# A change to a kernel

A Trainium2 kernel in Tile. Each change is traced through the code before it is run; then its result is given, and at the end why.

## The inputs

From the reference program:

~~~python
kernel_name = 'mk_perceiver_d2_seqx_r4_c8f04e'
~~~

The reference program's inputs, by name, type and shape:

~~~text
x: float32 [2, 256, 256]
ctx_1024: float32 [2, 4096, 256]
mask_1x1xSxS2_ik0: int32 [1, 1, 256, 4096]
L0_attn_W_DQ: float32 [256, 32]
L0_attn_b_DQ: float32 [32]
L0_attn_W_UQ: float32 [32, 1024]
L0_attn_b_UQ: float32 [1024]
L0_attn_W_DKV: float32 [256, 32]
L0_attn_b_DKV: float32 [32]
L0_attn_W_UK: float32 [32, 1024]
L0_attn_b_UK: float32 [1024]
L0_attn_W_UV: float32 [32, 1024]
L0_attn_b_UV: float32 [1024]
L0_attn_W_QR: float32 [32, 256]
L0_attn_b_QR: float32 [256]
L0_attn_W_KR: float32 [256, 32]
L0_attn_b_KR: float32 [32]
L0_attn_W_O: float32 [1024, 256]
L0_attn_b_O: float32 [256]
L0_ffn_gate_w: float32 [8, 256]
L0_ffn_we_gate: float32 [8, 256, 688]
L0_ffn_we_up: float32 [8, 256, 688]
L0_ffn_we_down: float32 [8, 688, 256]
L0_ffn_sw_gate: float32 [256, 688]
L0_ffn_sw_up: float32 [256, 688]
L0_ffn_sw_down: float32 [688, 256]
L1_xattn_w_out: float32 [256, 256]
L1_xattn_b_out: float32 [256]
L1_attn_Wq: float32 [256, 256]
L1_attn_bq: float32 [256]
L1_attn_Wk: float32 [256, 256]
L1_attn_bk: float32 [256]
L1_attn_Wv: float32 [256, 256]
L1_attn_bv: float32 [256]
L1_ffn_sim_matrix: float32 [256, 16]
L1_ffn_gates: float32 [16]
L1_ffn_q_proj: float32 [16, 256, 64]
L1_ffn_k_proj: float32 [16, 256, 64]
L1_ffn_v_proj: float32 [16, 256, 64]
L1_ffn_o_proj: float32 [16, 64, 256]
~~~

## The kernel

This version passes the check below. Parts that the changes do not touch are left out, as marked.

~~~python
import math
from contextlib import ExitStack
import concourse.bass as bass
import concourse.tile as tile
from concourse import mybir
from concourse.masks import make_identity
from concourse._compat import with_exitstack
F32 = mybir.dt.float32
BF16 = mybir.dt.bfloat16
I32 = mybir.dt.int32
AF = mybir.ActivationFunctionType
ALU = mybir.AluOpType
AX = mybir.AxisListType
PSUM = bass.MemoryType.PSUM
P = 128
B, S, D = 2, 256, 256
NT = 4
S2 = 4096
NKC = S2 // P
NEG = -1e20
@with_exitstack
def tile_perceiver(ctx: ExitStack, tc: tile.TileContext, t):
    nc = tc.nc
    def pool(es, name, bufs, space=None):
        kw = {} if space is None else {"space": space}
        return es.enter_context(tc.tile_pool(name=name, bufs=bufs, **kw))
# ... lines 27 to 30 left out
    def evac(out, in_):
        turn[0] ^= 1
        if turn[0]:
            nc.vector.tensor_copy(out, in_)
        else:
            nc.scalar.copy(out, in_)
    def bcast(ap, n):
        return ap.unsqueeze(len(ap.shape)).to_broadcast(list(ap.shape) + [n])
    x = cst.tile([P, NT, D], F32, name="x")
    xn = cst.tile([P, NT, D], F32, name="xn")
    xnT = cst.tile([P, 2, NT * P], F32, name="xnT")
    nc.sync.dma_start(x, t["x"].rearrange("b (q p) d -> p (b q) d", p=P))
    V = big.tile([P, B * NKC, 16 * 17 + 16], F32, name="V")
# ... lines 44 to 47 left out
    ident = cst.tile([P, P], F32, name="ident")
    make_identity(nc, ident)
    identb = cst.tile([P, P], BF16, name="identb")
    nc.vector.tensor_copy(identb, ident)
    eps = cst.tile([P, 1], F32, name="eps")
    nc.gpsimd.memset(eps, 1e-5)
    ones = cst.tile([P, P], F32, name="ones")
    nc.gpsimd.memset(ones, 1.0)
    upper = cst.tile([P, P], F32, name="upper")
# ... lines 57 to 60 left out
    falling = cst.tile([P, 16], F32, name="falling")
    nc.gpsimd.iota(falling, pattern=[[-1, 16]], base=16, channel_multiplier=0, allow_small_or_imprecise_dtypes=True)
    stack = cst.tile([P, 32], F32, name="stack")
    for g in range(4):
        nc.gpsimd.tensor_copy(stack[32 * g : 32 * g + 32, :], ident[32 * g : 32 * g + 32, 32 * g : 32 * g + 32])
    mvc = cst.tile([P, NT, 2], F32, name="mvc")
    mvd = cst.tile([P, NT, 2], F32, name="mvd")
    gw = cst.tile([P, 2, 8], F32, name="gw")
    ready = cst.tile([P, 1], F32, name="ready")
    def get_ready(func):
        tc.keep_in_program_order(nc.scalar.activation(ready, eps, func))
    def layernorm_stats(mv, sm, tt):
        st = sm.tile([P, 6], F32, name="st", bufs=2)
        nc.vector.bn_stats(st, x[:, tt, :])
        nc.vector.bn_aggr(mv[:, tt, :], st)
    def layernorm_T(es, tag, scale_rows=None, mv=None, then=None, between=None, turn=None):
        sm = pool(es, f"ln_{tag}", 1)
        pt, name = turn or (pool(es, f"lnp_{tag}", 2, PSUM), "ps_t")
        if mv is None:
            mv = sm.tile([P, NT, 2], F32, name="mv")
            for tt in range(NT):
                layernorm_stats(mv, sm, tt)
        rstd = sm.tile([P, NT], F32, name="rstd")
        rooted = nc.scalar.activation(rstd, mv[:, :, 1], AF.Sqrt, bias=eps)
        if then is not None:
            get_ready(then)
        nc.vector.reciprocal(rstd, rstd)
        if scale_rows is not None:
            nc.vector.tensor_mul(
                rstd.rearrange("p (b q) -> p b q", q=2), rstd.rearrange("p (b q) -> p b q", q=2),
                scale_rows.unsqueeze(1).to_broadcast([P, 2, 2]),
            )
        for tt in range(NT):
            nc.vector.tensor_scalar(
                xn[:, tt, :], x[:, tt, :], mv[:, tt, 0:1], rstd[:, tt : tt + 1],
                op0=ALU.subtract, op1=ALU.mult,
            )
        if between is not None:
            between()
        transpose_tokens(pt, xnT, xn, name)
        return rooted
    def transpose_tokens(pt, dst, src, name="ps_t"):
        for k in range(2):
            ps = pt.tile([P, NT * P], F32, name=name)
            for tt in range(NT):
                nc.tensor.transpose(
                    ps[:, tt * P : (tt + 1) * P], src[:, tt, k * P : (k + 1) * P], ident
                )
            evac(dst[:, k, :], ps)
    def chosen_two(sm, vals, n, tag, far):
        rank = falling[:, 0:n].unsqueeze(1).to_broadcast([P, NT, n])
        top = sm.tile([P, NT], F32, name=f"top{tag}")
        both = sm.tile([P, 2, NT, n], F32, name=f"sel{tag}")
        sel = [both[:, i] for i in range(2)]
        rest = sm.tile([P, NT, n], F32, name=f"rest{tag}")
        for i, v in enumerate((vals, rest)):
            s = sel[i]
            nc.vector.reduce_max(top, v, axis=AX.X)
            nc.vector.tensor_tensor(s, v, bcast(top, n), ALU.is_equal)
            nc.vector.tensor_tensor(s, s, rank, ALU.mult)
            nc.vector.reduce_max(top, s, axis=AX.X)
            nc.vector.tensor_tensor(s, s, bcast(top, n), ALU.is_equal)
            if i == 0:
                nc.vector.scalar_tensor_tensor(rest, s, -far, vals, op0=ALU.mult, op1=ALU.add)
        return both
    maskN = big.tile([P, 2, S2], BF16, name="maskN")
    maskA = big.tile([P, 8, S], BF16, name="maskA")
    maskM = big.tile([P, 24, S], I32, name="maskM")
    anyq = big.tile([P, 2], F32, name="anyq")
    anyb = big.tile([P, S], BF16, name="anyb")
    def step_tiles(s):
        return (2 - 2 * (s % 2), 3 - 2 * (s % 2)), s // 2
    added_tiles = sorted(step_tiles(s)[0][0] * 8 + 2 * step_tiles(s)[1] for s in (1, 3, 5, 7))
    by_vector = [step_tiles(6)[0][0] * 8 + 2 * step_tiles(6)[1]]
    ADDED = {kt: 2 * n for n, kt in enumerate(added_tiles)}
    KEPT = {kt: 2 * n for n, kt in enumerate(k for k in range(0, NKC, 2) if k not in ADDED)}
    TILES, ALWAYS = 15, 9
    dr = pool(ctx, "dram", 1, bass.MemoryType.DRAM)
    xnd = dr.tile([NT * P, D], F32, name="xnd")
    eod = dr.tile([TILES * P, D], F32, name="eod")
    onesd = dr.tile([8, P], F32, name="onesd")
    zerosd = dr.tile([4, 64], F32, name="zerosd")
    maxd = dr.tile([32, S], F32, name="maxd")
    nc.scalar.dma_start(onesd, ones[0:8, :])
    pad = cst.tile([P, 2, 32], F32, name="pad")
# ... lines 146 to 149 left out
    with ExitStack() as es:
# ... lines 151 to 153 left out
        FB = 1024
        def load_ctx(e, fb):
            ct = ctp.tile([P, 2, FB], F32, name="ct")
            nc.sync.dma_start(
                ct, t["ctxT"][e].rearrange("(k p) f -> p k f", p=P)[:, :, fb * FB : (fb + 1) * FB]
            )
            n0 = e * NKC + fb * (FB // P)
            cn = ctp.tile([P, FB // P, D], F32, name="cn")
            nc.sync.dma_start(
                cn,
                t["ctx"][e, fb * FB : (fb + 1) * FB, :].rearrange("(n p) d -> p n d", p=P),
# ... lines 165 to 172 left out
        pp = pool(es, "ph", 3, PSUM)
        pa = pool(es, "pacc", 2, PSUM)
        w1 = wm.tile([P, 2, 2, 97], F32, name="w1")
        nc.vector.memset(w1, 0.0)
        b1 = wm.tile([97, 2], F32, name="b1")
        nc.vector.memset(b1, 0.0)
        for j, at, n in ((0, 0, "DQ"), (0, 64, "DQ"), (1, 0, "DKV"), (1, 64, "KR")):
# ... lines 180 to 186 left out
        wO = wt.tile([P, 8, D], F32, name="wO")
        nc.gpsimd.dma_start(wO, t["L0_attn_W_O"].rearrange("(h p) c -> p h c", p=P))
        wup = wt.tile([33, 3, 1024], F32, name="wup")
        for j, n in enumerate(("UQ", "UK", "UV")):
            nc.gpsimd.dma_start(wup[0:32, j, :], t[f"L0_attn_W_{n}"])
            nc.gpsimd.dma_start(wup[32:33, j, :], t[f"L0_attn_b_{n}"].unsqueeze(0))
        wqr = wt.tile([33, 256], F32, name="wqr")
        nc.gpsimd.dma_start(wqr[0:32, :], t["L0_attn_W_QR"])
        nc.gpsimd.dma_start(wqr[32:33, :], t["L0_attn_b_QR"].unsqueeze(0))
        up = wt.tile([P, 3, 8, 64], F32, name="up")
# ... lines 197 to 201 left out
        M = wm.tile([96, 8, 64], F32, name="M")
        nc.vector.memset(M, 0.0)
        N4 = wm.tile([P, 2, D], F32, name="N4")
        bO = wm.tile([P, D], F32, name="bO")
        nc.gpsimd.dma_start(bO, t["L0_attn_b_O"].partition_broadcast(P))
        with nc.allow_non_contiguous_dma(reason="small"):
            nc.gpsimd.dma_start(gw, t["gate_wT"].rearrange("(k p) e -> p k e", p=P))
        def factor(j):
            pv = pp.tile([P, 2, D], F32, name="ph").rearrange("p a b -> p (a b)").rearrange("p (h c) -> p h c", c=64)
            for h in range(8):
                nc.tensor.transpose(pv[:, h, 0:33], wup[:, j, h * P : (h + 1) * P], ident[0:33, 0:33])
            nc.scalar.copy(up[:, j, :, 0:33], pv[:, :, 0:33])
        def mla_weights():
            for j in range(1, 3):
                factor(j)
            pm = pp.tile([P, 2, D], F32, name="ph")
# ... lines 218 to 229 left out
            pn = pp.tile([P, 2, D], F32, name="ph")
# ... lines 231 to 237 left out
        def mla_bias():
            pb = pp.tile([P, 2, D], F32, name="ph")
# ... lines 240 to 245 left out
            rows = ctp.tile([P, 2, FB], F32, name="ct")[:, 0, 0:D]
            nc.scalar.copy(rows, pb[:, 0, :])
            pb = pp.tile([P, 2, D], F32, name="ph")
            nc.tensor.matmul(pb[:, 0, :], lhsT=ones, rhs=rows, start=True, stop=True)
            nc.vector.tensor_add(bO, pb[:, 0, :], bO)
        anyp = mp.tile([P, 2, 8], F32, name="anyp")
        def mask_part(i, pp):
            if i < 16:
                qb, c = i // 8, i % 8
                mi = mp.tile([P, 512], I32, name="mi", bufs=2)
                nc.scalar.dma_start(mi, t["mask"][0, 0, qb * P : (qb + 1) * P, c * 512 : (c + 1) * 512])
                dst = maskN[:, qb, c * 512 : (c + 1) * 512]
                nc.vector.tensor_scalar(dst, mi, 0.0, NEG, op0=ALU.is_equal, op1=ALU.mult)
                nc.vector.reduce_max(anyp[:, qb, c : c + 1], dst, axis=AX.X)
            elif i == 16:
                nc.vector.reduce_max(anyq, anyp, axis=AX.X)
                nc.vector.tensor_scalar(anyq, anyq, NEG / 2, None, op0=ALU.is_gt)
                rows = mp.tile([P, 2, P], F32, name="anyrows")
                nc.vector.tensor_copy(rows, bcast(anyq, P))
                pq = pp.tile([P, 2, D], F32, name="ph")
# ... lines 266 to 271 left out
            else:
                kt = 2 * (i - 17)
                mi = mp.tile([P, 512], I32, name="mi", bufs=2)
                v = mi.rearrange("p (n q) -> p n q", q=S)
                nc.scalar.dma_start(v, t["maskT"][kt * P : (kt + 2) * P, :].rearrange("(n p) q -> p n q", p=P))
                rows = anyb.unsqueeze(1).to_broadcast([P, 2, S])
                if kt in ADDED:
                    dst = maskA[:, ADDED[kt] : ADDED[kt] + 2, :]
                    nc.vector.scalar_tensor_tensor(dst, v, 0.0, rows, op0=ALU.is_equal, op1=ALU.mult)
                    nc.vector.tensor_scalar(dst, dst, NEG, None, op0=ALU.mult)
                else:
                    dst = maskM[:, KEPT[kt] : KEPT[kt] + 2, :]
                    nc.vector.scalar_tensor_tensor(dst, v, 0.0, rows, op0=ALU.is_equal, op1=ALU.mult)
                    nc.vector.tensor_scalar(dst, dst, -1.0, 1.0, op0=ALU.mult, op1=ALU.add)
        def columns(s):
            return 17 + min(16, max(0, (3 * (s - 20) + 1) // 2))
        pairs = [(e, fc) for e in range(B) for fc in range(0, NKC, 2)]
        acc = {}
        def second(e, fc, g, cn):
            for j in range(2):
                for qb in range(2):
                    nc.tensor.matmul(
# ... lines 294 to 296 left out
                        start=(fc + j == 0),
                        stop=(fc + j == NKC - 1),
                    )
            if fc + 2 == NKC:
                for qb in range(2):
                    xs = x[:, e * 2 + qb, :]
                    nc.vector.tensor_add(xs, acc[e][qb], xs)
        waiting = None
        for e, fc in pairs:
            fb = fc // 8
            if fc % 8 == 0:
                nxt = (e, fb + 1) if fb + 1 < 4 else (e + 1, 0)
                if nxt[0] < B:
                    cts[nxt] = load_ctx(*nxt)
            if fc == 0:
                acc[e] = [pa.tile([P, D], F32, name=f"acc{qb}") for qb in range(2)]
            ct, cn = cts[(e, fb)]
            ph = pp.tile([P, 2, D], F32, name="ph")
# ... lines 315 to 321 left out
            g = gp.tile([P, 2, D], F32, name="g")
# ... lines 323 to 326 left out
            s = e * 16 + fc // 2
            with tc.issue_after(gelu.ins):
                for i in (s,) if s < 16 else (16,) if s == 19 else range(columns(s), columns(s + 1)):
                    mask_part(i, pp)
        second(*waiting)
        get_ready(AF.Sqrt)
        factor(0)
        layernorm_T(es, "b", then=AF.Exp, between=mla_weights, turn=(pp, "ph"))
        mla_bias()
    with ExitStack() as es:
# ... lines 337 to 342 left out
        scale = 1.0 / math.sqrt(128 + 32)
        cq = wk.tile([P, NT * P], F32, name="cq")
        ck_ = wk.tile([P, NT * P], F32, name="ck_")
        nc.gpsimd.memset(cq[96:128, :], 0.0)
        for j, (dst, m) in enumerate(((ck_, 96), (cq, 97))):
            jj = 1 - j
            pc = p_sc.tile([P, 512], F32, name="sc")
# ... lines 350 to 354 left out
        ckv = wk.tile([P, NT, 32], F32, name="ckv")
        G = wk.tile([P, 4, NT * P], F32, name="G")
        def keys_of(p):
            pg = p_sc.tile([P, 512], F32, name="sc")
            for j in range(2):
                nc.tensor.matmul(
                    pg[64 * j : 64 * j + 64, :], lhsT=M[:, 2 * p + j, :], rhs=ck_[0:96, :], start=True, stop=True
                )
            nc.vector.tensor_scalar_mul(G[:, p, :], pg, scale)
        def tokens_of_latents():
            pk = p_j.tile([P, D], F32, name="pj")[:, 0:P].rearrange("p (n c) -> p n c", c=32)
            for tt in range(NT):
                nc.tensor.transpose(pk[:, tt, :], ck_[0:32, tt * P : (tt + 1) * P], ident[0:32, 0:32])
            nc.vector.tensor_copy(ckv, pk)
        def scores(b, p):
            scs = [p_sc.tile([P, 2, S], F32, name="sc") for _ in range(2)]
# ... lines 371 to 378 left out
            for j in range(2):
                sc = scs[j]
                mx = wk2.tile([P, 2], F32, name="mx", bufs=4)
                nc.vector.tensor_reduce(mx, sc, axis=AX.X, op=ALU.max, negate=True)
                pr = wk2.tile([P, 2, S], F32, name="pr", bufs=6)
                den = wk2.tile([P, 2], F32, name="den", bufs=4)
# ... lines 385 to 393 left out
        uT = wk.tile([P, B, 2, S], F32, name="uT")
        def turned_probs(prs):
            prTs = []
            for j in range(2):
                pT = p_t.tile([P, 2, S], F32, name="pT")
# ... lines 399 to 403 left out
                prT = wk2.tile([P, 2, S], F32, name="prT", bufs=8)
# ... lines 405 to 407 left out
        def values(b, grp, prTs):
            pu = p_u.tile([P, S], F32, name="pu")
            for kb in range(2):
                for j in (3, 0, 1, 2):
                    nc.tensor.matmul(
                        pu[32 * j : 32 * j + 32, :], lhsT=ckv[:, 2 * b + kb, :], rhs=prTs[j][:, kb, :],
                        start=(kb == 0), stop=(kb == 1),
                    )
            nc.vector.tensor_copy(uT[:, b, grp, :], pu)
        def project_out(b):
            for qb in range(2):
                tt = b * 2 + qb
                px = p_j.tile([P, D], F32, name="pj")
                for grp in range(2):
                    nc.tensor.matmul(
                        px, lhsT=uT[:, b, grp, qb * P : (qb + 1) * P], rhs=N4[:, grp, :],
                        start=(grp == 0), stop=(grp == 1),
                    )
                nc.vector.tensor_add(x[:, tt, :], px, x[:, tt, :])
                layernorm_stats(mvc, wk, tt)
# ... lines 428 to 432 left out
        def finish_pair(b, p, prs):
            prTs, turned = turned_probs(prs)
            four.extend(prTs)
            if p % 2:
                with tc.issue_after(turned.ins):
                    values(b, p // 2, four)
                four.clear()
                if p == 3:
                    project_out(b)
# ... lines 442 to 454 left out
    with ExitStack() as es:
        wp = pool(es, "moe_w", 2)
        DF = 688
        NC6 = 6
        size = [P] * 5 + [DF - 5 * P]
        def load_expert(e, into=None):
# ... lines 461 to 466 left out
            wg, wu, wd = into or (
                wp.tile([P, 2, DF], F32, name="wg"), wp.tile([P, 2, DF], F32, name="wu"),
                wp.tile([P, NC6, D], F32, name="wd"),
# ... lines 470 to 479 left out
        sm = pool(es, "moe_s", 1)
# ... lines 481 to 483 left out
        steps = sm.tile([P, 4], F32, name="steps")
        nc.gpsimd.iota(steps, pattern=[[P, 4]], base=0, channel_multiplier=0, allow_small_or_imprecise_dtypes=True)
        place = sm.tile([P, P], F32, name="place")
        nc.gpsimd.iota(place, pattern=[[1, P]], base=1, channel_multiplier=0, allow_small_or_imprecise_dtypes=True)
        tiles = sm.tile([P, TILES], F32, name="tiles")
        nc.gpsimd.iota(tiles, pattern=[[1, TILES]], base=0, channel_multiplier=0, allow_small_or_imprecise_dtypes=True)
        token = sm.tile([P, NT], F32, name="token")
        nc.gpsimd.iota(token, pattern=[[P, NT]], base=0, channel_multiplier=1, allow_small_or_imprecise_dtypes=True)
        upto = sm.tile([P, 8, 8], F32, name="upto")
# ... lines 493 to 496 left out
        def token_tile(tt):
            return [xnT[:, k, tt * P : (tt + 1) * P] for k in range(2)]
        def up(xT, w):
            wg, wu, _ = w
            ga = ps.tile([P, 512], F32, name="ga")
            gb = ps.tile([P, 512], F32, name="gb")
            ua = ps.tile([P, 512], F32, name="ua")
# ... lines 504 to 506 left out
            h = hp.tile([P, DF], F32, name="h")
# ... lines 508 to 513 left out
        def turned(h):
            pT = ps.tile([P, 8, P], F32, name="pT")
            for c in range(NC6):
                m = size[c]
                nc.tensor.transpose(pT[0:m, c, :], h[:, c * P : c * P + m], ident)
            hT = hp.tile([P, NC6, P], F32, name="hT")
            nc.scalar.copy(hT[:, 0:4, :], pT[:, 0:4, :])
            nc.vector.tensor_copy(hT[:, 4, :], pT[:, 4, :])
            turned_last[0] = nc.vector.tensor_copy(hT[0 : size[5], 5, :], pT[0 : size[5], 5, :])
            return hT
        def down(hT, w):
            py = ps.tile([P, D], F32, name="py")
            for c in range(NC6):
                m = size[c]
                nc.tensor.matmul(py, lhsT=hT[0:m, c, :], rhs=w[2][0:m, c, :], start=(c == 0), stop=(c == NC6 - 1))
            return py
        def gathered(j, xg=None):
            xg = hp.tile([P, D], F32, name="xg") if xg is None else xg
            nc.gpsimd.indirect_dma_start(
                out=xg, out_offset=None, in_=xnd,
                in_offset=bass.IndirectOffsetOnAxis(ap=slot_token[:, j : j + 1], axis=0),
            )
            return xg
        def slot_tile(xg):
            px = ps2.tile([P, D], F32, name="px")
            for k in range(2):
                nc.tensor.transpose(px[:, k * P : (k + 1) * P], xg[:, k * P : (k + 1) * P], ident)
            xT = hp.tile([P, 2, P], F32, name="xT")
            nc.vector.tensor_copy(xT, px.rearrange("p (k q) -> p k q", k=2))
            return [xT[:, k, :] for k in range(2)]
        def keep(j, py):
            eo = hp.tile([P, D], F32, name="eo")
            nc.scalar.copy(eo, py)
            nc.scalar.dma_start(eod[j * P : (j + 1) * P, :], eo)
        def add_shared(tt, py):
            nc.vector.tensor_add(x[:, tt, :], py, x[:, tt, :])
        pl = ps2.tile([P, D], F32, name="px")[:, 0 : NT * 8].rearrange("p (n e) -> p n e", e=8)
# ... lines 551 to 556 left out
        prob = sm.tile([P, NT, 8], F32, name="prob")
        red = sm.tile([P, NT], F32, name="red")
# ... lines 559 to 564 left out
        two = chosen_two(sm, prob, 8, "moe", 4.0)
        chosen = sm.tile([P, NT, 8], F32, name="chosen")
# ... lines 567 to 569 left out
        pc = ps2.tile([P, D], F32, name="px")[:, 0:64].rearrange("p (a n e) -> p a n e", a=2, e=8)
# ... lines 571 to 573 left out
        before = sm.tile([P, NT + 1, 8], F32, name="before")
# ... lines 575 to 577 left out
        more = sm.tile([P, 8, 4], F32, name="more")
# ... lines 579 to 581 left out
        count = sm.tile([P, 8], F32, name="count")
        nc.vector.reduce_sum(count, more, axis=AX.X)
        sums = sm.tile([P, 8, 8], F32, name="sums")
        nc.vector.tensor_tensor(sums, upto, count.unsqueeze(1).to_broadcast([P, 8, 8]), ALU.mult)
        end = sm.tile([P, 8], F32, name="end")
        nc.vector.reduce_sum(end, sums, axis=AX.X)
        past = sm.tile([1, TILES, 8], F32, name="past")
# ... lines 589 to 591 left out
        which = sm.tile([1, TILES + 1], F32, name="which")
# ... lines 593 to 595 left out
        whichi = sm.tile([1, TILES + 1], I32, name="whichi")
        nc.vector.tensor_copy(whichi, which)
        rank = sm.tile([P, NT, 8], F32, name="rank")
        nc.vector.tensor_add(rank, pc[:, 1], before[:, 0:NT, :])
        part = sm.tile([P, 2, NT, 8], F32, name="part")
        nc.vector.tensor_tensor(part, two, rank.unsqueeze(1).to_broadcast([P, 2, NT, 8]), ALU.mult)
        rk = sm.tile([P, 2, NT], F32, name="rk")
# ... lines 603 to 607 left out
        tl = sm.tile([P, 2, NT], F32, name="tl")
        nc.vector.reduce_sum(tl, part, axis=AX.X)
        over = sm.tile([P, 2, NT, 3], F32, name="over")
# ... lines 611 to 613 left out
        dv = sm.tile([P, 2, NT], F32, name="dv")
# ... lines 615 to 617 left out
        inplace = sm.tile([P, 2, NT, P], F32, name="inplace")
        intile = sm.tile([P, 2, NT, TILES], F32, name="intile")
# ... lines 620 to 628 left out
        pt = ps2.tile([P, D], F32, name="px")[:, 0:TILES]
# ... lines 630 to 635 left out
        slot_token = sm.tile([P, TILES], I32, name="slot_token")
        nc.vector.tensor_copy(slot_token, pt)
        nc.vector.scalar_tensor_tensor(tl, tl, float(P), rk, op0=ALU.mult, op1=ALU.add)
        slot = sm.tile([P, 2, NT], I32, name="slot")
        nc.vector.tensor_scalar_add(slot, tl, -1.0)
        def expert_of(j):
            return nc.values_load(
                whichi[0:1, j : j + 1], engines=[mybir.EngineType.SP], min_val=0, max_val=7,
                skip_runtime_bounds_check_because="a sum of eight comparisons, at most seven by the minimum",
            )
# ... lines 646 to 656 left out
        def rest(j):
            with tc.If(n_tiles > j):
                load_expert(expert_of(j), shared)
                xg = hp.tile([P, D], F32, name="xgr", bufs=1)
                xT = slot_tile(gathered(j, xg))
                keep(j, down(turned(up(xT, shared)), shared))
                if j + 1 < TILES:
                    rest(j + 1)
# ... lines 665 to 671 left out
        G = {}
        for n, u in enumerate(work):
# ... lines 674 to 702 left out
            if u == ("e", 3):
                nc.vector.tensor_tensor(part, two, prob.unsqueeze(1).to_broadcast([P, 2, NT, 8]), ALU.mult)
                cw = sm.tile([P, 2, NT], F32, name="cw")
# ... lines 706 to 710 left out
            if u == ("e", ALWAYS - 1):
                for tt in range(NT):
                    for i in range(2):
                        G[tt, i] = hp.tile([P, D], F32, name="G", bufs=8)
# ... lines 715 to 719 left out
    wh = last.enter_context(tc.tile_pool(name="ha_w", bufs=1, side="right"))
    wq = wh.tile([P, 3, 2, D], F32, name="wq")
    bq = wh.tile([P, 3, 2], F32, name="bq")
    dft = wh.tile([P, 2, D], F32, name="dft")
    gates = wh.tile([P, 16], F32, name="gates")
    sig = wh.tile([P, 16], F32, name="sig")
    with ExitStack() as es:
        kp = pool(es, "xk", 1)
        sm = pool(es, "xa", 2)
        wk = pool(es, "xa1", 1)
        UNITS = [(b, h) for b in range(B) for h in range(16)]
        KEYS = 5
        kbuf = []
        for i in range(KEYS):
            kbuf.append(kp.tile([P, 1024], F32, name=f"keys{i}"))
        def load_keys(u):
            if u >= len(UNITS):
                return
            b, h = UNITS[u]
            for g in range(4):
                nc.sync.dma_start(
                    kbuf[u % KEYS][32 * g : 32 * g + 16, :],
                    t["ctxT"][b, 16 * h : 16 * h + 16, g * 1024 : (g + 1) * 1024],
                )
        def set_ones(i, queues):
            for g in range(4):
                queues[g % len(queues)].dma_start(
                    kbuf[i][32 * g + 16 : 32 * g + 32, :],
                    onesd.rearrange("a b -> (a b)").unsqueeze(0).to_broadcast([16, 1024]),
                )
# ... lines 750 to 752 left out
        wo = wk.tile([P, 2, D], F32, name="wo")
        nc.sync.dma_start(wo, t["w_outT"].rearrange("(k p) c -> p k c", p=P))
        bo = wk.tile([P, D], F32, name="bo")
        nc.gpsimd.dma_start(bo, t["L1_xattn_b_out"].partition_broadcast(P))
        QN = 5
        q0 = wk.tile([P, QN, S], F32, name="q0")
# ... lines 759 to 785 left out
        p_e = pool(es, "xa_e", 3, PSUM)
        p_a = pool(es, "xa_a", 1, PSUM)
        pa = p_a.tile([P, S], F32, name="pav")
        ao = xn
        LEAD = 12
        mxs = {}
        nc.vector.tensor_copy(pad[:, :, 0:16], xn[:, 0:2, 0:16])
        pt = p_e.tile([P, 512], F32, name="pe")[:, 0:S]
# ... lines 794 to 800 left out
        def max_mms(i):
            u, s = divmod(i, 8)
            b, h = UNITS[u]
            qb, c, gp = s // 4, (s // 2) % 2, s % 2
            if s == 3:
                load_keys(u + 2)
                load_queries(u + 2, (nc.sync,))
            if s == 0:
                mxs[u] = sm.tile([P, 2, 4], F32, name="mx", bufs=3)
            pm = p_s.tile([P, 2, 512], F32, name="pm")
            for j in range(2):
                g = 2 * gp + j
                nc.tensor.matmul(
                    pm[:, j, :], lhsT=q0[32 * g : 32 * g + 32, u % QN, qb * P : (qb + 1) * P],
                    rhs=kbuf[u % KEYS][32 * g : 32 * g + 32, c * 512 : (c + 1) * 512], start=True, stop=True,
                )
            junk = sm.tile([P, 2, 512], F32, name="junk", bufs=1)
            view = maskN[:, qb, :].rearrange("p (g c k) -> p g c k", g=4, c=2)[:, 2 * gp : 2 * gp + 2, c, :]
            nc.vector.tensor_tensor_reduce(
                out=junk, in0=pm, in1=view, scale=1.0, scalar=-3.0e38, op0=ALU.add, op1=ALU.max,
                accum_out=mxs[u][:, qb, s % 4 : s % 4 + 1],
            )
        def reduce_max_of(u):
            last_max = nc.vector.tensor_reduce(mneg[:, :, 0], mxs.pop(u), axis=AX.X, op=ALU.max, negate=True)
            rows = sm.tile([P, 2, 32], F32, name="mrows")
            nc.vector.transpose(rows.rearrange("p t i -> p (t i)"), mneg.rearrange("p t i -> p (t i)"))
            nc.sync.dma_start(maxd[u].rearrange("(t n i) -> n t i", t=2, n=4), rows[0:P:32])
            nc.sync.dma_start(q0[16:P:32, u % QN, :], maxd[u].unsqueeze(0).to_broadcast([4, S]))
            return last_max
        mneg = wk.tile([P, 2, 32], F32, name="mneg")
        nc.vector.memset(mneg, 0.0)
        av4 = wk.tile([P, 4, S], F32, name="av4")
        def finish(u):
            nc.scalar.copy(av4[:, u % 4, :], pa)
        def combine_four(u):
            pt = p_e.tile([P, 512], F32, name="pe")[:, 0:S]
            for n in range(4):
                nc.tensor.matmul(pt[32 * n : 32 * n + 32, :], lhsT=stack, rhs=av4[:, n, :], start=True, stop=True)
            avs = sm.tile([P, S], F32, name="avs")
            nc.scalar.copy(avs, pt)
            return avs
        def divide_four(u, avs):
            b, h = UNITS[u - 3]
            pt = p_e.tile([P, 512], F32, name="pe")[:, 0:S]
            for qb in range(2):
                nc.tensor.transpose(pt[:, qb * P : (qb + 1) * P], avs[:, qb * P : (qb + 1) * P], ident)
            ptv = pt.rearrange("p (t n w) -> p t n w", t=2, n=4)
            den = sm.tile([P, 2, 4], F32, name="den4")
            nc.vector.reciprocal(den, ptv[:, :, :, 16])
            return nc.vector.tensor_tensor(
                ao[:, 2 * b : 2 * b + 2, 16 * h : 16 * h + 64].rearrange("p t (n w) -> p t n w", w=16),
                ptv[:, :, :, 0:16], bcast(den, 16), ALU.mult,
            )
        def combine(u):
            b, h = UNITS[u]
            av = av4[:, u % 4, :]
            pt = p_e.tile([P, 512], F32, name="pe")
# ... lines 858 to 862 left out
            den = sm.tile([P, 2], F32, name="den")
            nc.vector.reciprocal(den, ptv[:, :, 16:17].rearrange("p t w -> p (t w)"))
            return nc.vector.tensor_tensor(
                ao[:, 2 * b : 2 * b + 2, 16 * h : 16 * h + 16], ptv[:, :, 0:16], bcast(den, 16), ALU.mult
            )
        held = []
        later = []
        done = summed = divided = None
        n_steps = 8 * len(UNITS)
        for T in range(-LEAD, n_steps + 4):
            i = T + LEAD
            tiles = []
            if 0 <= T < n_steps:
                u, s = divmod(T, 8)
                b, h = UNITS[u]
                gs, tp = step_tiles(s)
                for g in gs:
                    pe = p_e.tile([P, 512], F32, name="pe")
                    kt = g * 8 + 2 * tp
                    added = kt in ADDED
                    if added:
                        nc.tensor.matmul(
                            pe, lhsT=identb, rhs=maskA[:, ADDED[kt] : ADDED[kt] + 2, :].rearrange("p j q -> p (j q)"),
                            start=True, stop=False,
                        )
                    tiles.append((g, kt, pe, added))
            if i < n_steps:
                max_mms(i)
            for kt, e in later:
                mul = nc.vector.scalar_tensor_tensor(
                    e, e, 3.0e38, maskM[:, KEPT[kt] : KEPT[kt] + 2, :], op0=ALU.min, op1=ALU.mult
                )
                if divided is not None:
                    tc.add_manual_dep(
                        mul.ins, divided.ins.name,
                        mybir.DependencyInfo(mybir.DependencyClass.NoSync, mybir.DependencyReason.DATA),
                        reason="order",
                    )
            later = []
            if tiles:
                for j in range(2):
                    for g, kt, pe, added in tiles:
                        k0 = (2 * tp + j) * P
                        nc.tensor.matmul(
                            pe[:, j * S : (j + 1) * S], lhsT=kbuf[u % KEYS][32 * g : 32 * g + 32, k0 : k0 + P],
                            rhs=q0[32 * g : 32 * g + 32, u % QN, :], start=not added, stop=(j == 1 or not added),
                        )
                now = []
                for g, kt, pe, added in tiles:
                    e = sm.tile([P, 2, S], F32, name="e", bufs=10)
                    nc.scalar.activation(e.rearrange("p j q -> p (j q)"), pe, AF.Exp, scale=1.0 / 16.0)
                    if not added:
                        if kt in by_vector or (i >= n_steps and g == gs[0]):
                            later.append((kt, e))
                        else:
                            ei = e.bitcast(I32)
                            nc.gpsimd.tensor_tensor(ei, ei, maskM[:, KEPT[kt] : KEPT[kt] + 2, :], ALU.mult)
                    now.append((kt, e))
                if T == n_steps - 1:
                    tc.keep_in_program_order(nc.scalar.activation(sig, gates, AF.Exp, scale=-1.0))
                    nc.vector.tensor_scalar_add(sig, sig, 1.0)
                    nc.vector.reciprocal(sig, sig)
                    get_ready(AF.Sqrt)
            if summed is not None:
                divided = divide_four(*summed)
                summed = None
            if done is not None and done >= len(UNITS) - 4:
                divided = combine(done)
            elif done is not None and done % 4 == 3:
                summed = (done, combine_four(done))
            done = None
            if len(held) == 3 or (held and not tiles):
                hu, hs, ht = held.pop(0)
                hb, hh = UNITS[hu]
                for j in range(2):
                    for m, (kt, e) in enumerate(ht):
                        n = 2 * j + m
                        nc.tensor.matmul(
                            pa[32 * n : 32 * n + 32, :], lhsT=V[:, hb * NKC + kt + j, 17 * hh : 17 * hh + 32],
                            rhs=e[:, j, :], start=(hs == 0), stop=(hs == 7),
                        )
                if hs == 7:
                    finish(hu)
                    done = hu
            if tiles:
                held.append((u, s, now))
            if i % 8 == 7 and i < n_steps:
                last_max = reduce_max_of(i // 8)
                if i == 7:
                    with tc.issue_after(last_max.ins):
                        for tt in range(NT):
                            nc.vector.tensor_add(x[:, tt, :], x[:, tt, :], bo)
        wqe = wh.tile([P, 3, 2, D], F32, name="wqe")
        wqf = wqe.rearrange("p j m d -> p (j m d)")
        for n0 in (0, 8):
            pm = p_s.tile([P, 2, 512], F32, name="pm")
# ... lines 959 to 965 left out
            nc.vector.tensor_copy(wqf[:, n0 * P : n1 * P], pmf[:, 0 : (n1 - n0) * P])
        if done is not None:
            combine(done)
        transpose_tokens(p_s, xnT, ao, "pm")
        for tt in range(NT):
            po = p_e.tile([P, D], F32, name="pe")
# ... lines 972 to 978 left out
    mvf = wl.tile([P, NT, 2], F32, name="mvf")
    WD = wl.tile([P, 3, 2, D], F32, name="WD")
    bD = wl.tile([P, 3, D], F32, name="bD")
    nc.gpsimd.memset(bD, 0.0)
    with ExitStack() as es:
        p_w = pool(es, "ha_w", 3, PSUM)
        for j in (1, 2, 0):
            pw = p_w.tile([P, 512], F32, name="pw")
# ... lines 987 to 993 left out
        for j in (1, 2, 0):
            pw = p_w.tile([P, 512], F32, name="pw")
# ... lines 996 to 1000 left out
    with ExitStack() as es:
        wk = pool(es, "ha", 1)
        wk2 = pool(es, "ha2", 2)
        idft = wk.tile([P, 2, D], F32, name="idft")
        nc.sync.dma_start(idft, t["idft"].rearrange("(k p) e -> p k e", p=P))
        sim = wl.tile([P, 2, 16], F32, name="sim")
        with nc.allow_non_contiguous_dma(reason="small"):
            nc.sync.dma_start(sim, t["L1_ffn_sim_matrix"].rearrange("(k p) e -> p k e", p=P))
        proj = wl.tile([P, 3, 2, 1024], F32, name="proj")
# ... lines 1010 to 1015 left out
        oproj = wl.tile([P, 8, D], F32, name="oproj")
# ... lines 1017 to 1021 left out
        NR = D // 2 + 1
        def spectrum(j, b):
            pf = ps.tile([P, 2, D], F32, name="pf")
            for tb in range(2):
                tt = 2 * b + tb
                for k in range(2):
                    nc.tensor.matmul(
                        pf[:, tb, :], lhsT=xnT[:, k, tt * P : (tt + 1) * P], rhs=WD[:, j, k, :],
                        start=(k == 0), stop=False,
                    )
                nc.tensor.matmul(pf[:, tb, :], lhsT=ones, rhs=bD[:, j, :], start=False, stop=True)
            return pf
        def magnitudes(eng, sq, tag):
            n = sq.shape[1]
            eng.tensor_tensor(sq[:, :, 1 : NR - 1], sq[:, :, 1 : NR - 1], sq[:, :, NR:D], ALU.add)
            mag = wk2.tile([P, n, NR], F32, name=f"mag{tag}")
            nc.scalar.activation(mag, sq[:, :, 0:NR], AF.Sqrt)
            return mag
        def product_real(out, tmp, a, b_, conj):
            nc.vector.tensor_mul(out[:, :, 0:NR], a[:, :, 0:NR], b_[:, :, 0:NR])
            nc.vector.tensor_mul(tmp, a[:, :, NR:D], b_[:, :, NR:D])
            orr = out[:, :, 1 : NR - 1]
            nc.vector.tensor_tensor(orr, orr, tmp, ALU.add if conj else ALU.subtract)
        def product_imag(out, tmp, a, b_, conj):
            oi = out[:, :, NR:D]
            nc.vector.tensor_mul(oi, a[:, :, NR:D], b_[:, :, 1 : NR - 1])
            nc.vector.tensor_mul(tmp, a[:, :, 1 : NR - 1], b_[:, :, NR:D])
            nc.vector.tensor_tensor(oi, oi, tmp, ALU.subtract if conj else ALU.add)
        xks = {}
        def keys_values(b, fk, fv):
            eng = nc.gpsimd if b else nc.vector
            ks = wk2.tile([P, 2, D], F32, name="ks")
            nc.scalar.copy(ks, fk)
            sq = wk2.tile([P, 4, D], F32, name="sqkv")
            nc.scalar.activation(sq[:, 0:2, :], fk, AF.Square)
            nc.scalar.activation(sq[:, 2:4, :], fv, AF.Square)
            xk = wk2.tile([P, 2, D], F32, name="xk")
            tmp = wk2.tile([P, 2, NR - 2], F32, name="tmp")
            product_real(xk, tmp, fv, ks, False)
            mag = magnitudes(eng, sq, "kv")
            tmp = wk2.tile([P, 2, NR - 2], F32, name="tmp")
# ... lines 1063 to 1070 left out
        def query_magnitudes(fq):
            sq = wk2.tile([P, 2, D], F32, name="sqq")
            nc.scalar.activation(sq, fq, AF.Square)
            mag = magnitudes(nc.gpsimd, sq, "q")
            nc.gpsimd.tensor_scalar_add(mag, mag, 1e-8)
            return mag
        def query_units(fq, mag):
            qn = wk2.tile([P, 2, D], F32, name="qn")
            nc.vector.reciprocal(mag, mag)
            nc.vector.tensor_mul(qn[:, :, 0:NR], fq[:, :, 0:NR], mag)
            nc.vector.tensor_mul(qn[:, :, NR:D], fq[:, :, NR:D], mag[:, :, 1 : NR - 1])
            return qn
        def running_sum(b):
            pc = ps2.tile([P, 2, D], F32, name="pc")
            nc.tensor.matmul(pc[:, 0, :], lhsT=upper, rhs=xks[b][:, 0, :], start=True, stop=True)
            nc.tensor.matmul(pc[:, 1, :], lhsT=ones, rhs=xks[b][:, 0, :], start=True, stop=False)
            nc.tensor.matmul(pc[:, 1, :], lhsT=upper, rhs=xks[b][:, 1, :], start=False, stop=True)
            return pc
        def back(b, pc, qn):
            z = wk2.tile([P, 2, D], F32, name="z")
            tmp = wk2.tile([P, 2, NR - 2], F32, name="tmp")
            product_real(z, tmp, pc, qn, True)
            tmp = wk2.tile([P, 2, NR - 2], F32, name="tmp")
            product_imag(z, tmp, pc, qn, True)
            pt = ps.tile([P, 2, S], F32, name="pf")
# ... lines 1096 to 1098 left out
            zT = wk2.tile([P, 2, S], F32, name="zT")
            nc.scalar.copy(zT, pt)
            po = ps.tile([P, 2, D], F32, name="pf")
# ... lines 1102 to 1121 left out
        sims = wl.tile([P, 2, 16], F32, name="sims")
# ... lines 1123 to 1126 left out
        pg = ps.tile([P, 2, D], F32, name="pf")
        for k in range(2):
            nc.tensor.matmul(pg[:, 0, 0:16], lhsT=ones, rhs=sims[:, k, :], start=(k == 0), stop=(k == 1))
        rs = wl.tile([P, 16], F32, name="rs")
# ... lines 1131 to 1135 left out
    with ExitStack() as es:
# ... lines 1137 to 1141 left out
        pa = pool(es, "me_a", 4, PSUM)
        E = 16
        sq = wk2.tile([P, D], F32, name="sq2")
        rn = wk.tile([P, NT], F32, name="rn")
# ... lines 1146 to 1148 left out
        early = wk.tile([P, 1], F32, name="early")
# ... lines 1150 to 1152 left out
        select = wk.tile([E, E, 64], F32, name="select")
        nc.gpsimd.tensor_copy(select, bcast(ident[0:E, 0:E], 64))
        selectf = select.rearrange("e f d -> e (f d)")
        causal = wk.tile([P, 2, S], F32, name="causal")
# ... lines 1157 to 1161 left out
        pg = pa.tile([P, 2, S], F32, name="pa")
# ... lines 1163 to 1168 left out
        lg = wk.tile([P, NT, E], F32, name="lg")
# ... lines 1170 to 1173 left out
        rw = wk.tile([P, NT, E], F32, name="rw")
        nc.vector.tensor_scalar_max(rw, lg, 0.0)
        red = wk.tile([P, NT], F32, name="red2")
# ... lines 1177 to 1179 left out
        two = chosen_two(wk, lg, E, "me", 1e4)
        sel = two[:, 0]
        nc.vector.tensor_add(sel, two[:, 0], two[:, 1])
        mask = wk.tile([P, NT, E], F32, name="mask")
        nc.vector.tensor_scalar(mask, lg, 0.0, None, op0=ALU.is_gt)
        none = wk.tile([P, NT], F32, name="none")
# ... lines 1186 to 1193 left out
        qkv = wk.tile([P, NT, 4, 64], F32, name="qkv")
        def project(tt, j):
            pp = pb.tile([P, 1024], F32, name="pp")
# ... lines 1197 to 1202 left out
            pw = wk2.tile([P, 1024], F32, name="pw", bufs=3)
# ... lines 1204 to 1215 left out
        def attention(b):
            tts = (2 * b, 2 * b + 1)
            pt = pa.tile([P, 2, S], F32, name="pa")
# ... lines 1219 to 1221 left out
            qkT = wk2.tile([64, 2, S], F32, name="qkT")
            nc.scalar.copy(qkT, pt[0:64])
            yield
            psc = pa.tile([P, 2, S], F32, name="pa")
# ... lines 1226 to 1229 left out
            sc = wk2.tile([P, 2, S], F32, name="sc2")
            mx = wk2.tile([P, 2], F32, name="mx2")
# ... lines 1232 to 1237 left out
            pr = wk2.tile([P, 2, S], F32, name="pr2")
            den = wk2.tile([P, 2], F32, name="den2")
# ... lines 1240 to 1246 left out
            pt = pa.tile([P, 2, S], F32, name="pa")
            for n, tt in enumerate(tts):
                nc.tensor.transpose(pt[0:E, 0, n * P : (n + 1) * P], rw[:, tt, :], ident)
            rwT = wk2.tile([E, S], F32, name="rwT")
            nc.scalar.copy(rwT, pt[0:E, 0, :])
            R = wk2.tile([P, 8, S], F32, name="R")
            for h in range(2):
                pR = pb.tile([P, 1024], F32, name="pp")
# ... lines 1255 to 1262 left out
            pt = pa.tile([P, 2, S], F32, name="pa")
# ... lines 1264 to 1266 left out
            prT = wk2.tile([P, 3 * P], F32, name="prT2")
            nc.scalar.copy(prT, pt.rearrange("p a b -> p (a b)")[:, 0 : 3 * P])
            yield
            pv = pa.tile([P, 2, S], F32, name="pa")
# ... lines 1271 to 1274 left out
            at = wk2.tile([P, S], F32, name="at")
# ... lines 1276 to 1281 left out
            po = pa.tile([P, 2, D], F32, name="pa")
# ... lines 1283 to 1303 left out
_AS_THEY_COME = [
# ... lines 1305 to 1311 left out
def _spectra():
    import numpy as np
    k, n = np.arange(D // 2 + 1), np.arange(D)
    angle = 2.0 * np.pi * np.outer(n, k) / D
    twice = np.where((k == 0) | (k == D // 2), 1.0, 2.0)
    dft = np.concatenate([np.cos(angle), -np.sin(angle[:, 1:-1])], axis=1)
    idft = np.concatenate([np.cos(angle) * twice, -2.0 * np.sin(angle[:, 1:-1])], axis=1).T / D
    return np.ascontiguousarray(dft.astype(np.float32)), np.ascontiguousarray(idft.astype(np.float32))
def kernel(**inputs):
# ... lines 1321 to 1335 left out
    for n, a in laid.items():
        a = np.ascontiguousarray(a)
        arrays[f"in_{n}"] = a
        t[n] = nc.dram_tensor(f"in_{n}", a.shape, mybir.dt.from_np(a.dtype), kind="ExternalInput").ap()
    t["out"] = nc.dram_tensor("out_0", (B, S, D), F32, kind="ExternalOutput").ap()
# ... lines 1341 to 1345 left out
~~~

## The check

Each version is built for the chip and then run in the instruction-level simulator with its race detector on. The run must end, and the outputs must be finite and agree with the reference within bounds. A version can fail by a data race, a semaphore race, a deadlock, NaN or inf, wrong values, a read of memory that it has not written, or a refusal by the build. The simulator fills memory that was never written with NaN and refuses most reads of bytes that still belong to an earlier tile. Tile gives a tile its slot at its first write; tiles of one tag take their slots in the order in which the code first writes them, while other ready work may be reordered; a deadlock over slots is found when the kernel is built. The race detector takes semaphore waits and drains, with what follows from them, as order. Queue order serves between TensorE's matmuls and transposes, except in the row-tile case below; on another engine it does not order a compute instruction's write after an earlier compute instruction's read, whatever the distance. It also counts as data races, when nothing orders them, two engines on one PSUM bank and 32-partition quadrant, reads included; two matmuls from different row tiles of one tiling mode into one bank and quadrant; and two Pool instructions in which different Q7 cores both read or both write the same 16 partitions, the cores being counted from each operand's start partition. A wait on an engine's compute instruction covers its earlier compute instructions. Most reads of SBUF or PSUM bytes last written under another tensor's name are refused, padding included.

## Change 1, to the kernel above

~~~diff
--- before.py
+++ after.py
@@ -128,12 +128,14 @@
     maskM = big.tile([P, 24, S], I32, name="maskM")
     anyq = big.tile([P, 2], F32, name="anyq")
     anyb = big.tile([P, S], BF16, name="anyb")
-    def step_tiles(s):
-        return (2 - 2 * (s % 2), 3 - 2 * (s % 2)), s // 2
-    added_tiles = sorted(step_tiles(s)[0][0] * 8 + 2 * step_tiles(s)[1] for s in (1, 3, 5, 7))
-    by_vector = [step_tiles(6)[0][0] * 8 + 2 * step_tiles(6)[1]]
-    ADDED = {kt: 2 * n for n, kt in enumerate(added_tiles)}
-    KEPT = {kt: 2 * n for n, kt in enumerate(k for k in range(0, NKC, 2) if k not in ADDED)}
+    def first_bank(s):
+        return 16 * (1 - s % 2) + 2 * (s // 2), 16 * (1 - s % 2) + 2 * (s // 2) + 1
+    def second_bank(s):
+        return 8 + s, 24 + s
+    BANKS = [first_bank(s) for s in range(8)] + [second_bank(s) for s in range(8)]
+    by_vector = [first_bank(s)[0] for s in (2, 6)]
+    ADDED = {first_bank(s)[0]: 2 * n for n, s in enumerate((1, 3, 5, 7))}
+    KEPT = {kt: 2 * n for n, kt in enumerate(b[0] for b in BANKS if b[0] not in ADDED)}
     TILES, ALWAYS = 15, 9
     dr = pool(ctx, "dram", 1, bass.MemoryType.DRAM)
     xnd = dr.tile([NT * P, D], F32, name="xnd")
@@ -270,10 +272,10 @@
                     nc.vector.tensor_scalar_mul(maskN[:, qb, :], maskN[:, qb, :], anyq[:, qb : qb + 1])
                 nc.vector.tensor_copy(anyb, pq[:, 0, :])
             else:
-                kt = 2 * (i - 17)
+                kt, k1 = BANKS[i - 17]
                 mi = mp.tile([P, 512], I32, name="mi", bufs=2)
                 v = mi.rearrange("p (n q) -> p n q", q=S)
-                nc.scalar.dma_start(v, t["maskT"][kt * P : (kt + 2) * P, :].rearrange("(n p) q -> p n q", p=P))
+                nc.scalar.dma_start(v, t["maskT"].rearrange("(n p) q -> p n q", p=P)[:, kt : k1 + 1 : k1 - kt, :])
                 rows = anyb.unsqueeze(1).to_broadcast([P, 2, S])
                 if kt in ADDED:
                     dst = maskA[:, ADDED[kt] : ADDED[kt] + 2, :]
@@ -867,25 +869,42 @@
             )
         held = []
         later = []
+        EB = 10
         done = summed = divided = None
         n_steps = 8 * len(UNITS)
+        def energies(u, pe, kt, j, added):
+            g, k0 = kt // 8, kt % 8 * P
+            return nc.tensor.matmul(
+                pe[:, j * S : (j + 1) * S], lhsT=kbuf[u % KEYS][32 * g : 32 * g + 32, k0 : k0 + P],
+                rhs=q0[32 * g : 32 * g + 32, u % QN, :], start=not added, stop=(j == 1 or not added),
+            )
+        def exponentials(pe, bank, added, on_vector):
+            kt = bank[0]
+            e = sm.tile([P, 2, S], F32, name="e", bufs=EB)
+            nc.scalar.activation(e.rearrange("p j q -> p (j q)"), pe, AF.Exp, scale=1.0 / 16.0)
+            if not added:
+                if on_vector:
+                    later.append((kt, e))
+                else:
+                    ei = e.bitcast(I32)
+                    nc.gpsimd.tensor_tensor(ei, ei, maskM[:, KEPT[kt] : KEPT[kt] + 2, :], ALU.mult)
+            return bank, e
+        open_bank = None
         for T in range(-LEAD, n_steps + 4):
             i = T + LEAD
-            tiles = []
-            if 0 <= T < n_steps:
+            tiles = 0 <= T < n_steps
+            if tiles:
                 u, s = divmod(T, 8)
                 b, h = UNITS[u]
-                gs, tp = step_tiles(s)
-                for g in gs:
-                    pe = p_e.tile([P, 512], F32, name="pe")
-                    kt = g * 8 + 2 * tp
-                    added = kt in ADDED
-                    if added:
-                        nc.tensor.matmul(
-                            pe, lhsT=identb, rhs=maskA[:, ADDED[kt] : ADDED[kt] + 2, :].rearrange("p j q -> p (j q)"),
-                            start=True, stop=False,
-                        )
-                    tiles.append((g, kt, pe, added))
+                bank = first_bank(s)
+                pe = p_e.tile([P, 512], F32, name="pe")
+                added = bank[0] in ADDED
+                if added:
+                    nc.tensor.matmul(
+                        pe, lhsT=identb,
+                        rhs=maskA[:, ADDED[bank[0]] : ADDED[bank[0]] + 2, :].rearrange("p j q -> p (j q)"),
+                        start=True, stop=False,
+                    )
             if i < n_steps:
                 max_mms(i)
             for kt, e in later:
@@ -900,24 +919,24 @@
                     )
             later = []
             if tiles:
-                for j in range(2):
-                    for g, kt, pe, added in tiles:
-                        k0 = (2 * tp + j) * P
-                        nc.tensor.matmul(
-                            pe[:, j * S : (j + 1) * S], lhsT=kbuf[u % KEYS][32 * g : 32 * g + 32, k0 : k0 + P],
-                            rhs=q0[32 * g : 32 * g + 32, u % QN, :], start=not added, stop=(j == 1 or not added),
-                        )
-                now = []
-                for g, kt, pe, added in tiles:
-                    e = sm.tile([P, 2, S], F32, name="e", bufs=10)
-                    nc.scalar.activation(e.rearrange("p j q -> p (j q)"), pe, AF.Exp, scale=1.0 / 16.0)
-                    if not added:
-                        if kt in by_vector or (i >= n_steps and g == gs[0]):
-                            later.append((kt, e))
-                        else:
-                            ei = e.bitcast(I32)
-                            nc.gpsimd.tensor_tensor(ei, ei, maskM[:, KEPT[kt] : KEPT[kt] + 2, :], ALU.mult)
-                    now.append((kt, e))
+                energies(u, pe, bank[0], 0, added)
+            if open_bank is not None:
+                ou, os, ope, onow, before = open_bank
+                half = os % 2
+                after = energies(ou, ope, second_bank(os)[half], half, False)
+                tc.add_manual_dep(
+                    after.ins, before.ins.name,
+                    mybir.DependencyInfo(mybir.DependencyClass.Sync, mybir.DependencyReason.DATA), reason="bank",
+                )
+                onow.append(exponentials(ope, second_bank(os), False, False))
+                open_bank = None
+            if tiles:
+                energies(u, pe, bank[1], 1, added)
+                ope = p_e.tile([P, 512], F32, name="pe")
+                half = 1 - s % 2
+                before = energies(u, ope, second_bank(s)[half], half, False)
+                now = [exponentials(pe, bank, added, bank[0] in by_vector or i >= n_steps)]
+                open_bank = (u, s, ope, now, before)
                 if T == n_steps - 1:
                     tc.keep_in_program_order(nc.scalar.activation(sig, gates, AF.Exp, scale=-1.0))
                     nc.vector.tensor_scalar_add(sig, sig, 1.0)
@@ -935,10 +954,10 @@
                 hu, hs, ht = held.pop(0)
                 hb, hh = UNITS[hu]
                 for j in range(2):
-                    for m, (kt, e) in enumerate(ht):
+                    for m, (bank, e) in enumerate(ht):
                         n = 2 * j + m
                         nc.tensor.matmul(
-                            pa[32 * n : 32 * n + 32, :], lhsT=V[:, hb * NKC + kt + j, 17 * hh : 17 * hh + 32],
+                            pa[32 * n : 32 * n + 32, :], lhsT=V[:, hb * NKC + bank[j], 17 * hh : 17 * hh + 32],
                             rhs=e[:, j, :], start=(hs == 0), stop=(hs == 7),
                         )
                 if hs == 7:
~~~

### Trace

1. The diff, hunk by hunk.
- Hunk 1: `step_tiles` gives way to `first_bank`, `second_bank` and `BANKS`; `by_vector`, `ADDED` and `KEPT` are rebuilt. It touches the indices into `maskA` and `maskM`.
- Hunk 2: `mask_part` loads two key tiles `kt`, `k1` with step `k1 - kt` from `maskT` into tag `mi`.
- Hunk 3: helpers `energies` and `exponentials`; one `pe` tile at the head of a step, with the `identb` matmul when `added`. Tags `pe` (3 PSUM banks) and `e` (10 slots).
- Hunk 4: a second `pe` tile, `ope`, is half written in step T and completed in step T+1, with a manual Sync edge between its two matmuls.
- Hunk 5: the `V` index becomes `hb * NKC + bank[j]`.

2. Are all 32 key tiles covered once? `first_bank(s)` for s = 0..7 gives (16,17), (0,1), (18,19), (2,3), (20,21), (4,5), (22,23), (6,7). `second_bank(s)` gives (8,24), (9,25), up to (15,31). The union is 0..31 without a repeat. `ADDED` = {0:0, 2:2, 4:4, 6:6}, which fills the 8 rows of `maskA`. `KEPT` has 16, 18, 20, 22 at 0, 2, 4, 6 and 8..15 at 8..22; the last slice, 22:24, ends at the 24 rows of `maskM`. `by_vector` = [18, 22], both in `KEPT`.

3. Does the mask load match? `columns(16)` = 17 and `columns(31)` = 17 + min(16, 17) = 33, so i runs over 17..32 and `BANKS[i - 17]` over 0..15. For (16,17) the slice is 16:18:1; for (8,24) it is 8:25:16, tiles 8 and 24; for (15,31) it is 15:32:16, inside 32. The stride lies on the DRAM side and the last dimension stays 256 contiguous words. Slot j of the mask holds tile `bank[j]`. Each mask row is written here under its own name before the attention loop.

4. Do energies, mask and values agree on j? `energies` takes `g, k0 = kt // 8, kt % 8 * P`, the same as the old `g` and `(2 * tp + j) * P`. For tile 25: g = 3, k0 = 128, and `load_keys` puts keys 3072..4095 on partitions 96 onward, so the columns are keys 3200..3327. The call `second_bank(os)[half], half` writes tile `bank[half]` into column half `half`. In step s, `half = 1 - s % 2`; in the next step `half = os % 2`, the other half. So `e[:, j, :]` belongs to `bank[j]`, and `V[:, hb * NKC + bank[j], ...]` matches.

5. Are the written-bits safe? Both halves of `ope` use `start=True`. The second clears the bits of the bank but, as the Trainium skill page "PSUM — Partial Sum Buffer" states, not the data, and nothing accumulates onto the first half. For an added bank, the `identb` matmul has `start=True` over 512 columns and both energies accumulate with `start=False`. No other tile shares that bank while it is live.

6. Is `ht` complete when popped? `held.append((u, s, now))` stores the list with one entry at step T; `onow.append` adds the second at T+1. The pop needs `len(held) == 3`, first at T = 3 for step 0. At the end, n_steps = 256: T = 256 closes the bank of step 255, then pops step 253; T = 257 pops 254; T = 258 pops 255; T = 259 runs `combine(done)`. Every popped list has two entries, so n = 0..3 writes all four quadrants of `pa`. A `later` entry from T is multiplied at T+1, before its pop at T+3; the entry of T = 255 is multiplied at T = 256.

7. Does the deferred matmul read overwritten keys or queries? The closing matmul of unit u sits at T = 8u + 8. `load_keys(u + 5)` reuses that buffer and is traced in `max_mms` at i = 8(u+3) + 3, so T = 8u + 15. The query slot is reloaded at the same point. The read comes seven steps earlier in the trace. `load_queries` is left out and is not guessed at.

8. Do the `e` slots suffice? First writes run f0, s0, f1, s1 and so on, with s(T-1) and f(T) in step T. Before the pop at T, steps T-3..T-1 hold six tiles and f(T) one: seven, below `EB = 10`.

9. Can the three `pe` slots deadlock? At the head of step T, `ope(T-1)` is live. `pe(T)` takes a second slot. `ope(T-1)` is freed by its Exp, which needs only its closing matmul, traced before `ope(T)`. `ope(T)` takes the third slot, and `pe(T)` is freed by its own Exp. A `pt` of `combine`, `combine_four` or `divide_four` comes next, while only `ope(T)` is pinned; it waits for Exp instructions traced earlier in the step. One `pt` is taken per step, and its readers on ScalarE or VectorE do not depend on step T+1. `pe(T+1)` then waits for `pe(T)`'s slot or for `pt`'s, neither of which needs a later TensorE instruction. The closing matmul needs no new slot. No cycle forms.

10. Do two row tiles meet in one bank? `ope` is written from row group 1 (tile 8+s) and row group 3 (tile 24+s), over all 128 partitions of one bank. The PSUM page warns that different row tiles writing one bank and quadrant collide, and queue order does not serve for this pair. The closing line is `tc.add_manual_dep(after.ins, before.ins.name, ...DependencyClass.Sync...)`. The argument order equals that of the existing call, where the later `mul.ins` depends on `divided.ins`. The Sync class asks for a semaphore wait of `after` on `before`, which the detector counts as order. How the builder lowers a Sync edge between two TensorE instructions is left open here.

11. The other matmuls into shared banks. Both energies of `pe(T)` use one row group: 2 for even s, 0 for odd s. The `identb` matmul is a full 128-row matmul, another tiling mode, so queue order holds against the 32-row accumulations. On reuse of a slot, the first write waits for the Exp that read the earlier tile, and that Exp waited for both of its matmuls, so earlier row tiles are covered through semaphores. Neighbours in step s = 0 are groups 2 (`pe`), then closing `ope(T-1)` with os = 7, half 1, group 3, then 2 (`pe`), then group 3 into `ope(T)`: three distinct banks.

12. Removed block and engines. The old per-tile Exp and mask multiply survive in `exponentials`, with the same operands: ScalarE reads the whole bank after both halves, GpSimd multiplies `ei` by an I32 `maskM` slice in SBUF on 128 partitions, and VectorE reads the same slices. The second bank always goes to GpSimd, and 8..15 are keys of `KEPT`. No tile grows.

13. Weighing. Indices, mask slots, list contents and slot counts all close on printed lines. The riskiest new access is the closing matmul into `ope` from a second row tile, and the Sync `add_manual_dep` on `before` closes it. If that edge produced no wait, a PSUM data race would be met first; a slot deadlock on `pe` ranks below, since step 9 finds no cycle. The forecast is that the version passes.

Verdict before the run: it passes the check (chance of passing: 76 in 100).

### Result

The version failed with a data race.

~~~text
PsumBankConflict: PSUM bank conflict (core 0): PE WRITE(pe_2758) and the earlier PE WRITE(pe_2758) both use PSUM bank 5, partitions 0-31, and nothing orders them: the earlier instruction is PE instruction #837 and engine PE is only synchronized with PE instructions through #831. PSUM collision: two Tensor Engine matmuls from different row tiles (stationary operands at SBUF partitions 96 and 32, tiling mode 32x128) write the same PSUM bank quadrant (partitions 0-127 and 0-127) without ordering. The PE array runs different row tiles of one tiling mode concurrently; on trn2 this is NRT error 1004 (PSUM_COLLISION) at 4 or more fp32 columns per matmul and silently wrong sums at 1-2 columns.
Prior Instruction I-2759 :  PE Matmult out=[dt.float32@pe_2758_set+256:[[512, 128], [1, 256]]] in=[dt.float32@q0_2584_set+122880:[[1280, 32], [1, 256]], dt.float32@keys0_2559_set+98304:[[1024, 32], [1, 128]]] start_tensor_calc=True stop_tensor_calc=True tile_size=(32, 128) tile_position=(96, 0) 
Current Instruction I-2771 :  PE Matmult out=[dt.float32@pe_2758_set:[[512, 128], [1, 256]]] in=[dt.float32@q0_2584_set+40960:[[1280, 32], [1, 256]], dt.float32@keys0_2559_set+32768:[[1024, 32], [1, 128]]] start_tensor_calc=True stop_tensor_calc=True tile_size=(32, 128) tile_position=(32, 0)  update:S[PE_49]+=4
~~~

## Trying a fix

PE #837 (I-2759) is the opening matmul of `ope` in step 0: `half` = 1, key tile 24, row tile 96, columns 256 onward. I-2771 is its closing matmul in step 1: key tile 8, row tile 32, columns 0 onward, same bank 5. PE is synchronized only through #831, so the Sync edge on `before` gave no wait for #837, contrary to steps 10 and 13. `return 8 + s, 24 + s` sets this off by putting two row groups into every second bank. A repair here can be a real wait or an explicit drain between the two matmuls, or one row tile per bank. Pairing neighbouring tiles in `second_bank` supplies the latter without another engine, for all eight banks; masks, keys and `V` follow from it, the masks through `BANKS`. `first_bank` already keeps one row group per bank.

~~~diff
--- before.py
+++ after.py
@@ -132,5 +132,5 @@
         return 16 * (1 - s % 2) + 2 * (s // 2), 16 * (1 - s % 2) + 2 * (s // 2) + 1
     def second_bank(s):
-        return 8 + s, 24 + s
+        return 24 - 16 * (s % 2) + 2 * (s // 2), 25 - 16 * (s % 2) + 2 * (s // 2)
     BANKS = [first_bank(s) for s in range(8)] + [second_bank(s) for s in range(8)]
     by_vector = [first_bank(s)[0] for s in (2, 6)]
~~~

Even s gives (24,25) to (30,31), row group 3; odd s gives (8,9) to (14,15), row group 1. Both halves of `ope` then share a row tile, where queue order serves. All 32 tiles remain covered once, `KEPT` still has twelve keys, and the mask stride is 1. The split across steps, the slots and the lists are unchanged. A later fault hidden by this early stop is the main risk, and a pass is likely. Chance of passing: 88 in 100.

The patched version passed the check.

The run confirms that the pairs from `second_bank`, each within one row group, pass; the patched version was not run on a chip. The patch cures the fault: both halves of `ope` now come from one row tile. It gives up the pairing of row groups 1 and 3 in a bank, and keeps the half-bank split across steps. The Sync edge stays, though queue order now serves. An Exp of the first half, traced before the closing matmul, might also order the pair; that was not run.

## Why change 1 failed

The rule that decides the case is in the Trainium skill page "PSUM — Partial Sum Buffer": matmuls from different row tiles that write one bank and quadrant have to be synchronised by software. A request for an edge is not yet a wait, and queue order does not serve for this pair.

Before the change, each `pe` tile belonged to one `g`, so both of its energy matmuls came from one 32-row tile.

On a chip, the page measures status 1004 when such writes overlap, and these are 256 columns wide. Whether this pair overlaps, with other matmuls traced between them, is not run.

The trace in hindsight. Step 10 found the pair and the rule, then closed it wrongly: "The Sync class asks for a semaphore wait of `after` on `before`, which the detector counts as order." It assumed that a request becomes a wait when both ends are on TensorE, although its next sentence left the lowering open. Step 13 still wrote that the edge "closes it".

The printed code gave warning. `after` and `before` both come from `energies`, so both are `nc.tensor.matmul`. The existing call cited as support is `NoSync` and confirms only the argument order. The suspicion should have stayed open and led to a forecast of a PSUM data race.

Step 6 also names a `later` entry of T = 255 that does not exist: that step has s = 7, whose first bank (6, 7) is in `ADDED`, and the second bank never goes to `later`. Nothing turns on it. The counts of steps 2, 3, 7 and 8 and the pops of step 6 hold on recount. The slot deadlock that step 13 ranked second did not arise: the patched version passes with the same `pe` tiles in the same order.

To carry over. Where a change puts matmuls of two row tiles of one tiling mode into one PSUM bank and quadrant, check that a real wait or an explicit drain orders the second after the first, for instance a wait through another engine that waits for the first and is waited for by the second, or keep the tile to one row tile. A Sync `add_manual_dep` directly from matmul to matmul did not order the pair here.
